# A change to a kernel

A Trainium2 kernel in raw Bass. Each change is traced through the code before it is run; then its result is given, and at the end why.

## The inputs

The reference program's inputs, by name, type and shape:

~~~text
x: float32 [3125, 256]
src: int32 [50000]
dst: int32 [50000]
edge_weight: float32 [50000]
L0_gnn_fc_w: float32 [3, 256, 256]
L0_gnn_fc_b: float32 [3, 256]
L0_gnn_ch_w: float32 [3, 4, 64, 64]
L0_gnn_ch_b: float32 [3, 4, 64]
L0_gnn_mlp_w: float32 [256, 768]
L0_gnn_mlp_b: float32 [256]
L1_gnn_theta_w: float32 [256, 256]
L1_gnn_theta_b: float32 [256]
L1_gnn_phi_w: float32 [256, 256]
L1_gnn_phi_b: float32 [256]
L2_gnn_W: float32 [256, 256]
L2_gnn_a_left: float32 [8, 32]
L2_gnn_a_right: float32 [8, 32]
L3_gnn_thetas: float32 [3, 256, 256]
L3_gnn_phis: float32 [3, 256, 256]
L3_gnn_gammas: float32 [3, 256]
L3_gnn_betas: float32 [3, 256]
~~~

## The kernel

This version passes the check below. Parts that the changes do not touch are left out, as marked.

~~~python
import concourse.bass as bass
from concourse import mybir
from contextlib import ExitStack, contextmanager
F32 = mybir.dt.float32
BF16 = mybir.dt.bfloat16
F16 = mybir.dt.float16
I32 = mybir.dt.int32
ALU = mybir.AluOpType
ACT = mybir.ActivationFunctionType
AX = mybir.AxisListType
ds = bass.ds
P = 128
N = 3125
E = 50000
D = 256
NT = (N + P - 1) // P
NP = NT * P
LAST = N - (NT - 1) * P
GT = 4
NG = -(-E // (P * GT))
SETS = 6
ET = NG * GT
EP = ET * P
CHAIN = ET
# ... lines 25 to 27 left out
HEADS = 8
TW = D + HEADS
RW = D + 2 * HEADS
OB = 4
BT = 2 * GT
# ... lines 33 to 35 left out
LAYERS = 3
NODE_UNROLL = 5
EPS = 1e-5
OOB = 60000.0
class Count:
    def __init__(self, eng, sem):
        self.eng, self.sem, self.n, self.turn, self.per, self.at = eng, sem, 0, 0, 0, 0
    def inc(self, ins):
        self.n += 1
        ins.then_inc(self.sem, 1)
        return ins
    def value(self):
        return self.turn * self.per + self.n if self.per else self.n
    def wait(self):
        self.eng.wait_ge(self.sem, self.value())
    def link(self, ins):
        self.inc(ins)
        self.wait()
# ... lines 54 to 60 left out
        self.turn, self.per, self.n = 0, 0, start + turns * per
def pipelined(total, unroll, eng, *steps, flat=False, head=0):
# ... lines 63 to 79 left out
        self.sem, self.before = sem, 0
# ... lines 81 to 84 left out
class Stage:
    used = []
    def __init__(self, nc, name):
        self.nc, self.name, self.stack, self.sems = nc, name, ExitStack(), []
    def sem(self, name):
        self.sems.append(self.stack.enter_context(self.nc.semaphore(f"{self.name}_{name}")))
        return self.sems[-1]
    def __enter__(self):
        return self
    def block(self):
        block = self.stack.enter_context(self.nc.Block())
        before, Stage.used = Stage.used, sorted(s.num for s in self.sems)
        assert not set(before) & set(Stage.used)
        @block.gpsimd
        def _(eng):
            while before:
                n = 1
                while n < len(before) and before[n] == before[0] + n:
                    n += 1
                eng.sem_clear(range(before[0], before[0] + n))
                del before[:n]
# ... lines 106 to 108 left out
def build(nc, a, out):
    top = ExitStack()
    Stage.used = []
    with top:
        gathered = [Gathered(top.enter_context(nc.semaphore(f"gathered_{k}"))) for k in range(SETS)]
        def sb(name, shape, dt=F32):
            return top.enter_context(nc.sbuf_tensor(name, shape, dt))
        def dram(name, shape, dt=F32):
            return nc.dram_tensor(name, shape, dt).ap()
        def carve(base, *wanted):
            at, made = 0, []
# ... lines 120 to 134 left out
        X = sb("X", [P, NT, D])
        ARENA = sb("ARENA", [P, NT * 3 * RW])
        AGW_BASE = ARENA[:, 0:NT * RW]
        AGW = AGW_BASE.rearrange("p (t d) -> p t d", d=RW)
        AGG = AGW[:, :, 0:D]
        C = ARENA[:, NT * RW:NT * 2 * RW].rearrange("p (t d) -> p t d", d=RW)
        YBASE = ARENA[:, NT * 2 * RW:NT * 3 * RW]
        YW = YBASE[:, :].rearrange("p (t d) -> p t d", d=RW)
        Y = YW[:, :, 0:D]
        WORK = sb("WORK", [P, SETS * GT * TW + OB * GT * RW])
        GBASE, OBASE = WORK[:, 0:SETS * GT * TW], WORK[:, SETS * GT * TW:SETS * GT * TW + OB * GT * RW]
# ... lines 146 to 163 left out
        KJ, LOWROW, ALONE = sb("KJ", [P, 3, NT]), sb("LOWROW", [P, 2, P + 1]), sb("ALONE", [P, 2, NT])
        BROW, onesb = sb("BROW", [P, P + 1]), sb("onesb", [P, P], BF16)
        ident = sb("ident", [P, P])
# ... lines 167 to 169 left out
        before = sb("before", [P, P])
        upto = sb("upto", [P, P])
        iota_b = sb("iota_b", [P, P], BF16)
# ... lines 173 to 175 left out
        TURNED = sb("TURNED", [P, (3 * LAYERS + 3) * 2 * D])
        MW, TH1, DF1, W2, TH3, DF3 = carve(TURNED, ((LAYERS, 2, D), F32), *[((2, D), F32)] * 3, *[((LAYERS, 2, D), F32)] * 2)
# ... lines 178 to 181 left out
        DSTF, WE = sb("DSTF", [P, ET]), sb("WE", [P, ET])
# ... lines 183 to 189 left out
        ROWSUMS = sb("ROWSUMS", [P, 4 * NT])
        MV, RST, NMR = carve(ROWSUMS, ((NT, 2), F32), ((NT,), F32), ((NT,), F32))
        T = dram("table", [NP, D])
# ... lines 193 to 213 left out
        def setup():
            whole, part = E // CHAIN, E % CHAIN
# ... lines 216 to 220 left out
            key_tmp, iota_i, fc, ch, fcb, fcb_wide, hot, added, XT, TMP, spread, iota_pi = carve(
# ... lines 222 to 229 left out
            with Stage(nc, "set") as st:
# ... lines 231 to 239 left out
                block = st.block()
# ... lines 241 to 270 left out
                def _(eng):
# ... lines 272 to 278 left out
                    with nc.allow_non_contiguous_dma("the edge in front of each chain, and a bias across the partitions"):
                        ends = a["dst"][0:whole * CHAIN].rearrange("(p t) -> p t", t=CHAIN)[:, CHAIN - 1:CHAIN]
# ... lines 281 to 317 left out
                def _(eng):
# ... lines 319 to 349 left out
                    def turn(t, slot, _):
                        if t == 0:
                            eng.wait_ge(x_in, 16 * (NT // u + 1))
                            eng.wait_ge(filled, 1)
                        if t >= 3:
                            eng.wait_ge(xt, t - 2)
                        for k in range(2):
                            last = eng.transpose(cols[:, t % 3, k * P:(k + 1) * P], X[:, t, k * P:(k + 1) * P], ident[:, :])
                        last.then_inc(xturned, 1)
# ... lines 359 to 436 left out
                def _(eng):
# ... lines 438 to 462 left out
                    def scale(t, slot, _):
# ... lines 464 to 507 left out
        def numbers_and_weights_beside(st, name):
# ... lines 509 to 514 left out
            dhi, dlo, spread, mlp, th1, ph1, w2, B1b, AV, th3 = carve(
# ... lines 516 to 822 left out
        BS, MV5 = sb("BS", [P, NODE_UNROLL, 6]), sb("MV5", [P, NODE_UNROLL, 2])
# ... lines 824 to 838 left out
        def node_products(name, stage, w1, out1, w2=None, out2=None, gather=None, table=None, table2=None, scatter=None, marks=None,
                          norm=None, crossing=None, keep_turned=False):
            n2 = 0 if w2 is None else w2.shape[2]
            u = NODE_UNROLL
            with Stage(nc, name) as st:
                names = ("staged", "turned", "xt", "made", "moved", "done", "chain", "passed", "stored", "selected", "crossed", "mended",
                         "ends_turned", "carried")
                staged, turned, xt, made, moved, done, chain, passed, stored, selected, crossed, mended, ends_turned, carried = (st.sem(n) for n in names)
# ... lines 847 to 851 left out
                tps = st.stack.enter_context(nc.psum_tensor(f"{name}_t", [P, 2, 512], F32))
                mps = st.stack.enter_context(nc.psum_tensor(f"{name}_m", [P, 4, 512], F32))
                xps = st.stack.enter_context(nc.psum_tensor(f"{name}_x", [P, 2, 512], F32))
                block = st.block()
# ... lines 856 to 876 left out
                def _(eng):
                    eng.sem_inc(done, u)
                    def select(t, slot, _):
                        eng.wait_ge(crossed, t + 1)
                        eng.tensor_scalar(SEL[:, slot, :], iota_b[:, :], KJ[:, crossing, ds(t, 1)], None, ALU.is_equal).then_inc(selected, 1)
# ... lines 882 to 934 left out
                def _(eng):
# ... lines 936 to 950 left out
                    def turn(t, slot, _):
                        eng.wait_ge(staged, t + 1)
                        eng.wait_ge(xt, t + (u - 1))
                        here = R[:, slot, :] if norm is None else X[:, t, :]
                        for k in range(2):
                            last = eng.transpose(tps[:, t % 2, k * P:(k + 1) * P], here[:, k * P:(k + 1) * P], ident[:, :])
                        last.then_inc(turned, 1)
                    def product(t, slot, _):
                        eng.wait_ge(xt, t + (u + 1))
                        eng.wait_ge(done, t + 2)
                        here = C[:, t, 0:D] if keep_turned else XT[:, slot, :]
                        for k in range(2):
                            last = eng.matmul(mps[:, t % 4, 0:D], here[:, k * P:(k + 1) * P], w1[:, k, :],
                                              start=k == 0, stop=k == 1)
                        if n2:
                            for k in range(2):
                                last = eng.matmul(mps[:, t % 4, D:D + n2], here[:, k * P:(k + 1) * P], w2[:, k, :],
                                                  start=k == 0, stop=k == 1)
                        last.then_inc(made, 1)
# ... lines 970 to 972 left out
                def _(eng):
# ... lines 974 to 990 left out
                    def keep(t, slot, _):
                        eng.wait_ge(factors, t * 2 + 2)
                        eng.activation(tile_of(X, t), tile_of(X, t), ACT.Identity,
                                       bias=shift[:, slot:slot + 1], scale=factor[:, slot:slot + 1]).then_inc(staged, 1)
# ... lines 995 to 1001 left out
                    def _(eng):
                        for k in range(NT // u):
                            eng.wait_ge(done, u + (k + 1) * u)
                            for src, dst in tables:
                                eng.dma_start(dst[k * u * P:(k + 1) * u * P, :].rearrange("(t p) d -> p t d", p=P),
                                              src[:, k * u:(k + 1) * u, :]).then_inc(stored, 16)
                        eng.wait_ge(stored, NT // u * 16 * len(tables))
# ... lines 1009 to 1032 left out
        def edge_pass(name, index, ops, mask, weighted, beside=nothing_beside, picks=()):
# ... lines 1034 to 1040 left out
            with Stage(nc, name) as st:
                got = gathered
                stored = [st.sem(f"stored{b}") for b in range(OB // 2)]
                moved, linked = (st.sem(n) for n in ("moved", "linked"))
                if weighted:
                    mv = st.stack.enter_context(nc.psum_tensor(f"{name}_mv", [P, 4, 2 * D], F32))
                if picks:
                    keyed, laid, spread, hots, used = (st.sem(n) for n in ("keyed", "laid", "spread", "hots", "used"))
# ... lines 1049 to 1051 left out
                flat = side.get("flat", True)
                def beside_on(engine, eng):
                    return side[engine](eng) if engine in side else ([], [])
                block = st.block()
                @block.sync
                def _(eng):
                    def store(g, q, turn):
                        if g % 2:
                            eng.wait_ge(linked, g * GT + (GT + 8))
                            pair = O[:, g % OB - 1:g % OB + 1, :, :].rearrange("p g k d -> p (g k) d")
                            eng.dma_start(PRC[:, (g - 1) * GT:(g + 1) * GT, :], pair).then_inc(stored[g % OB // 2], 16)
                    early, late = beside_on("sync", eng)
                    pipelined(NG, U, eng, *early, (store, 0), *late, flat=flat)
                    for b in range(OB // 2):
                        eng.wait_ge(stored[b], 16 * -(-(NG // 2 - b) // (OB // 2)))
                @block.gpsimd
                def _(eng):
                    for g in range(NG):
                        q = g % SETS
                        if g >= SETS and weighted:
                            eng.wait_ge(moved, 2 * (g - SETS + 1))
                        elif g >= SETS:
                            eng.wait_ge(linked, GT * (g - SETS + 1) + 8)
                        for k in range(GT - (g in pick_of)):
                            t = g * GT + k
                            eng.indirect_dma_start(G[:, q * GT + k, 0:D], None, T,
                                                   bass.IndirectOffsetOnAxis(ap=index[:, t:t + 1], axis=0)).then_inc(got[q].sem, 16)
# ... lines 1079 to 1108 left out
                def _(eng):
                    def move(g, q, turn):
                        got[q % SETS].arrived(eng, turn * (U // SETS * GT) + (q // SETS * GT + GT))
                        for h in range(2):
                            eng.wait_ge(linked, g * GT + (2 * h + 2))
                            bank, first = mv[:, 2 * (q % 2) + h, :], q % SETS * GT + 2 * h
                            for k in range(2):
                                last = eng.activation(bank[:, k * D:(k + 1) * D], G[:, first + k, 0:D], ACT.Copy,
                                                      scale=WE[:, ds(g * GT + (2 * h + k), 1)])
                            last.then_inc(moved, 1)
                    early, late = beside_on("scalar", eng)
                    steps = [*early, *([(move, 0)] if weighted else []), *late]
                    if steps:
                        pipelined(NG, U, eng, *steps, flat=flat)
# ... lines 1123 to 1173 left out
        CT = C[:, :, 0:D].rearrange("p t (k n) -> p t k n", k=2)
        BNS, BMV, BF = sb("BNS", [P, 2, 7, 6]), sb("BMV", [P, 2, 2]), sb("BF", [P, 2, 2])
        def batch_norm(name, layer, gather, w1=None, table=None, out_rows=None):
            u = NODE_UNROLL
            SELS, CARRY, HALVES = carve(GBASE, ((u, P), F32), ((D,), F32), ((2, P), F32))
            with Stage(nc, name) as st:
# ... lines 1180 to 1184 left out
                ps = st.stack.enter_context(nc.psum_tensor(f"{name}_ps", [P, 4, 512], F32))
                tps = st.stack.enter_context(nc.psum_tensor(f"{name}_t", [P, 2, 512], F32))
                block = st.block()
                @block.gpsimd
                def _(eng):
                    rows, index = gather
                    for t in range(NT):
                        got[t % u].arrived(eng, t // u)
                        eng.indirect_dma_start(AGG[:, t, :], None, rows,
                                               bass.IndirectOffsetOnAxis(ap=index[:, t:t + 1], axis=0)).then_inc(got[t % u].sem, 16)
                @block.tensor
                def _(eng):
# ... lines 1197 to 1205 left out
                    def turn(t):
                        n = P if t < NT - 1 else LAST
                        eng.wait_ge(mended, t + 1)
                        if t >= 2:
                            eng.wait_ge(evicted, t - 1)
                        for k in range(2):
                            at = slice(k * P, (k + 1) * P)
                            eng.matmul(tps[:, t % 2, at], AGG[0:n, t, at], ident[0:n, :], start=True, stop=False)
                            last = eng.matmul(tps[:, t % 2, at], C[0:n, t, at], ident[0:n, :], start=False, stop=True)
                        last.then_inc(turned, 1)
# ... lines 1216 to 1254 left out
                def _(eng):
                    c = Count(eng, chain)
                    def select(t):
                        if t >= u:
                            eng.wait_ge(crossed, t - u + 1)
                        eng.tensor_scalar(SELS[:, t % u, :], iota_b[:, :], KJ[:, 2, t:t + 1], None, ALU.is_equal).then_inc(selected, 1)
# ... lines 1261 to 1309 left out
                    def factors_of(k):
                        at = slice(k * u, (k + 1) * u)
                        eng.wait_ge(rooted_rows, k + 1)
                        c.link(eng.reciprocal(RST[:, at], RST[:, at]))
                        c.link(eng.scalar_tensor_tensor(NMR[:, at], MV[:, at, 0], -1.0, RST[:, at], ALU.mult, ALU.mult))
                        eng.sem_inc(scaled_rows, 1)
# ... lines 1316 to 1321 left out
                def _(eng):
                    for k in range(NT // u):
                        if w1 is not None:
                            eng.wait_ge(moved, (k + 1) * u)
                            eng.dma_start(table[k * u * P:(k + 1) * u * P, :].rearrange("(t p) d -> p t d", p=P),
                                          AGG[:, k * u:(k + 1) * u, :]).then_inc(stored, 16)
                            continue
                        rows = slice(k * u, min((k + 1) * u, NT - 1))
                        eng.wait_ge(done, (k + 1) * u)
                        eng.dma_start(out_rows[rows.start * P:rows.stop * P, :].rearrange("(t p) d -> p t d", p=P), X[:, rows, :]).then_inc(stored, 16)
                    if w1 is None:
                        eng.dma_start(out_rows[(NT - 1) * P:N, :], X[0:LAST, NT - 1, :]).then_inc(stored, 16)
                    eng.wait_ge(stored, (NT // u + (w1 is None)) * 16)
            for g in got:
                g.close(u)
        def nothing_else(eng, t, slot, ps, done):
            eng.sem_inc(done, 1)
        def all_beside(*parts):
            def beside(st, name):
# ... lines 1341 to 1346 left out
                ends = {k: side[k] for side in sides for k in side if k.endswith("_end")}
                return dict({engine: steps_on(engine) for engine in ("vector", "tensor", "scalar", "sync")}, **ends)
            return beside
        def own_term_beside(w, bias=None):
            def beside(st, name):
                made, moved = st.sem("own_made"), st.sem("own_moved")
                own = st.stack.enter_context(nc.psum_tensor(f"{name}_own", [P, 2, 512], F32))
                def on_tensor(eng):
                    def multiply(g, q, turn):
                        if g < NT:
                            if g >= 2:
                                eng.wait_ge(moved, g - 1)
# ... lines 1359 to 1362 left out
                            last.then_inc(made, 1)
                    return [], [(multiply, 0)]
                def on_scalar(eng):
                    def move(g, q, turn):
                        if g < NT:
                            eng.wait_ge(made, g + 1)
                            eng.activation(C[:, g, 0:D], own[:, g % 2, 0:D], ACT.Copy).then_inc(moved, 1)
# ... lines 1370 to 1372 left out
        def copy_to(dst):
            def out1(eng, t, slot, ps):
                return eng.activation(tile_of(dst, t), ps, ACT.Copy)
            return out1
        def flow_l0():
            for l in range(LAYERS):
# ... lines 1379 to 1383 left out
                else:
                    def out1(eng, t, slot, ps):
                        return eng.activation(TMP[:, slot, :], ps, ACT.Copy)
                    def out2(eng, t, slot, ps, done):
                        eng.tensor_tensor(tile_of(X, t), TMP[:, slot, :], tile_of(X, t), ALU.add).then_inc(done, 1)
                    node_products("n3", stage_gcn(l), MW[:, l], out1, None, out2, gather=(PR, end_sum), crossing=0)
        def flow_l1():
            def add_bias(eng, t):
                return eng.tensor_tensor(tile_of(X, t), tile_of(X, t), MB[:, :], ALU.add)
            node_products("n4", None, DF1, copy_to(AGG), None, nothing_else, table=(AGG, T), norm=(add_bias,), marks=(first_src, flag_src),
                          keep_turned=True)
            edge_pass("e3", SRCI, (ALU.add, ALU.max), LOWE, False, all_beside(order_beside, own_term_beside(TH1, B1)))
        def attention_pass():
            W1, W2_ = BT + 1, BT + 2
            raw = YBASE[:, 0:ET * HEADS]
            HW = HEADS * W2_
            ER, WL, WM, EM, run, zed, lrelu, score, prob, DEN, low_by, same_by, scaled_row, first_i, er_first = carve(
                AGW_BASE, ((ET + 2, HEADS), F32), ((NB, W2_), F32), ((NB, W2_), F32), ((2, 2, HW), F32), ((HW,), F32),
                ((2, HW), F32), ((2, HW), F32), ((2, HW), F32), ((2, HW), F32), ((2, HW), F32), ((2, HW + 1), F32), ((2, HW), F32),
                ((D,), F32), ((1,), I32), ((HEADS,), F32))
            def heads(v):
                return v.rearrange("p (h t) -> p h t", h=HEADS)
            U = SETS
            with Stage(nc, "att") as st:
                got = gathered
                stored = [st.sem(f"stored{b}") for b in range(OB)]
                names = ("raw_in", "first", "er_in", "flags_in", "masks", "packed", "chain", "scored", "expd", "dens", "rowed", "weighed", "linked",
                         "dens_in", "rescaled", "made")
                (raw_in, first, er_in, flags_in, masks, packed, chain, scored, expd, dens, rowed, weighed, linked,
                 dens_in, rescaled, made) = (st.sem(n) for n in names)
                pp = st.stack.enter_context(nc.psum_tensor("att_p", [P, 2, 512], F32))
                gp = st.stack.enter_context(nc.psum_tensor("att_g", [P, 4, 2, D], F32))
                block = st.block()
                @block.sync
                def _(eng):
                    eng.dma_start(raw, ERE.rearrange("(p c) h -> p (c h)", p=P)).then_inc(raw_in, 16)
                    eng.wait_ge(masks, 1)
                    eng.dma_start(LOWE[:, :], flag_src.rearrange("(p c) o -> p (c o)", p=P)).then_inc(flags_in, 16)
                    def store(b, q, turn):
                        eng.wait_ge(rowed, b + 1)
                        for h in range(2):
                            eng.wait_ge(linked, b * BT + (h + 1) * GT)
                            eng.dma_start(PAC[:, ds(b * BT + h * GT, GT), :], OA[:, q % 2, h * GT:(h + 1) * GT, :]).then_inc(stored[q % 2 * 2 + h], 16)
                    pipelined(NB, U, eng, (store, 0), flat=True)
                    for k in range(OB):
                        eng.wait_ge(stored[k], 16 * -(-(NG - k) // OB))
                @block.gpsimd
                def _(eng):
                    eng.wait_ge(first, 1)
                    eng.indirect_dma_start(er_first, None, ERT, bass.IndirectOffsetOnAxis(ap=first_i, axis=0)).then_inc(er_in, 16)
                    for g in range(NG):
                        q = g % SETS
                        if g >= SETS:
                            eng.wait_ge(weighed, g - SETS + 1)
                        for k in range(GT):
                            t = g * GT + k
                            eng.indirect_dma_start(G[:, q * GT + k, :], None, T2,
                                                   bass.IndirectOffsetOnAxis(ap=SRCI[:, t:t + 1], axis=0)).then_inc(got[q].sem, 16)
                @block.scalar
                def _(eng):
                    def pack(b, q, turn):
                        if isinstance(b, int) and b == 0:
                            eng.wait_ge(masks, 12)
                        if not isinstance(b, int) or b >= 2:
                            eng.wait_ge(scored, b - 1)
                            eng.wait_ge(dens, b - 1)
                        for window, by in ((WL, low_by[:, q % 2, 0:HW]), (WM, same_by[:, q % 2, :])):
                            eng.activation(heads(by), window[:, ds(b, 1), :].broadcast_to([P, HEADS, W2_]), ACT.Copy)
                        for h in range(2):
                            s = (2 * q + h) % SETS
                            got[s].arrived(eng, turn * (2 * GT) + (2 * q + h) // SETS * GT + GT)
                        rows = G[:, 2 * q % SETS * GT:2 * q % SETS * GT + BT, D:TW]
                        eng.activation(heads(EM[:, q % 2, 0])[:, :, 1:W1], rows.rearrange("p t h -> p h t"), ACT.Copy).then_inc(packed, 1)
                    def exps(b, q, turn):
                        eng.wait_ge(scored, b + 1)
                        if not isinstance(b, int) or b >= 2:
                            eng.wait_ge(weighed, b * 2 - 2)
                        eng.activation(pp[:, q % 2, 0:HW], score[:, q % 2], ACT.Exp).then_inc(expd, 1)
                        if not isinstance(b, int) or b >= 2:
                            eng.wait_ge(dens, b - 1)
                        eng.activation(prob[:, q % 2], score[:, q % 2], ACT.Exp).then_inc(expd, 1)
                    def rows_of_block(b, q, turn):
                        eng.wait_ge(dens, b + 1)
                        if not isinstance(b, int) or b >= 2:
                            for h in range(2):
                                eng.wait_ge(stored[q % 2 * 2 + h], turn * (U // 2 * 16) + q // 2 * 16)
                        eng.activation(OA[:, q % 2, :, D:TW], heads(DEN[:, q % 2])[:, :, 1:W1].rearrange("p h t -> p t h"), ACT.Copy)
                        eng.activation(OA[:, q % 2, :, TW:RW], heads(EM[:, q % 2, 1])[:, :, 1:W1].rearrange("p h t -> p t h"), ACT.Copy).then_inc(rowed, 1)
                    pipelined(NB, U, eng, (pack, 1), (exps, 1), (rows_of_block, 0), flat=True)
                @block.vector
                def _(eng):
# ... lines 1475 to 1491 left out
                    for h in range(HEADS):
                        c.inc(eng.tensor_tensor_scan(ER[:, 1:ET + 1, h], NST[:, :], raw.rearrange("p (t h) -> p t h", h=HEADS)[:, :, h],
                                                     er_first[:, h:h + 1], ALU.mult, ALU.add))
                    c.wait()
                    def soft(b, q, turn):
                        i = q % 2
                        if not (isinstance(b, int) and b == 0):
                            eng.tensor_copy(heads(EM[:, i, 0])[:, :, 0:1], heads(EM[:, 1 - i, 1])[:, :, BT:W1]).then_inc(chain, 1)
                            eng.wait_ge(chain, b * 5)
                        eng.wait_ge(packed, b + 1)
                        eng.tensor_tensor_scan(run, low_by[:, i, 0:HW], EM[:, i, 0], LOW, ALU.add, ALU.max).then_inc(chain, 1)
                        if not isinstance(b, int) or b >= 2:
                            eng.wait_ge(rowed, b - 1)
                        eng.wait_ge(chain, b * 5 + 1)
                        rev = slice(None, None, -1)
                        eng.tensor_tensor_scan(EM[:, i, 1, rev], low_by[:, i, 1:HW + 1][:, rev], run[:, rev],
                                               LOW, ALU.add, ALU.max).then_inc(chain, 1)
                        eng.wait_ge(chain, b * 5 + 2)
                        er = ER[:, ds(b * BT, W2_), :].rearrange("p t h -> p h t").unsqueeze(1).broadcast_to([P, 2, HEADS, W2_])
                        eng.tensor_tensor(zed.rearrange("p k (h t) -> p k h t", h=HEADS), EM[:, i].rearrange("p k (h t) -> p k h t", h=HEADS),
                                          er, ALU.add).then_inc(chain, 1)
                        eng.wait_ge(chain, b * 5 + 3)
                        eng.scalar_tensor_tensor(lrelu, zed, 0.2, zed, ALU.mult, ALU.max).then_inc(chain, 1)
                        eng.wait_ge(chain, b * 5 + 4)
                        if not isinstance(b, int) or b >= 2:
                            eng.wait_ge(expd, b * 2 - 2)
                        eng.tensor_tensor(score[:, i], lrelu[:, 0], lrelu[:, 1], ALU.subtract).then_inc(scored, 1)
                    def gather_up(b, q, turn):
                        i = q % 2
                        at_start = isinstance(b, int) and b == 0
                        eng.wait_ge(expd, b * 2 + 2)
                        p = heads(pp[:, i, 0:HW])
                        eng.tensor_tensor(heads(prob[:, i])[:, :, 0:1], heads(prob[:, i])[:, :, 0:1], heads(DEN[:, 1 - i])[:, :, BT:W1], ALU.mult).then_inc(dens_in, 1)
                        if not at_start:
                            eng.wait_ge(linked, b * BT)
                            eng.tensor_tensor(scaled_row.rearrange("p (h c) -> p h c", h=HEADS),
                                              OA[:, 1 - i, BT - 1, 0:D].rearrange("p (h c) -> p h c", h=HEADS),
                                              p[:, :, 0:1].broadcast_to([P, HEADS, D // HEADS]), ALU.mult).then_inc(rescaled, 1)
# ... lines 1530 to 1533 left out
                        for h in range(2):
                            if h == 0 and not at_start:
                                eng.wait_ge(linked, b * BT)
                            for k in range(2):
                                s = (2 * q + h) % SETS * GT + 2 * k
                                rows = G[:, s:s + 2, 0:D].rearrange("p t (h c) -> p t h c", h=HEADS)
                                w = p[:, :, 1 + h * GT + 2 * k:1 + h * GT + 2 * k + 2].rearrange("p h t -> p t h")
                                last = eng.tensor_tensor(gp[:, 2 * h + k].rearrange("p t (h c) -> p t h c", h=HEADS), rows,
                                                         w.unsqueeze(3).broadcast_to([P, 2, HEADS, D // HEADS]), ALU.mult)
                                last.then_inc(made, 1)
                            eng.wait_ge(made, b * 4 + (h + 1) * 2)
                            eng.sem_inc(weighed, 1)
                            if not isinstance(b, int) or b >= 2:
                                eng.wait_ge(stored[i * 2 + h], turn * (U // 2 * 16) + q // 2 * 16)
                            for k in range(GT):
                                t = h * GT + k
                                here = gp[:, 2 * h + k // 2, k % 2, :]
                                if at_start and t == 0:
                                    eng.tensor_copy(OA[:, i, t, 0:D], here).then_inc(linked, 1)
                                    continue
                                if t == 0:
                                    eng.wait_ge(rescaled, b)
                                else:
                                    eng.wait_ge(linked, b * BT + t)
                                eng.scalar_tensor_tensor(OA[:, i, t, 0:D], OA[:, i, t - 1, 0:D] if t else scaled_row,
                                                         NST[:, ds(b * BT + t, 1)], here, ALU.mult, ALU.add).then_inc(linked, 1)
                    pipelined(NB, U, eng, (soft, 1), (gather_up, 0), flat=True)
                    eng.wait_ge(flags_in, 16)
# ... lines 1562 to 1611 stand in the diff
                    eng.wait_ge(turned, 1)
                    eng.tensor_tensor_scan(S8[H8, 0, :], LOWROW[H8, 0, 0:P], t8[H8, 0:P], LOW, ALU.add, ALU.max).then_inc(maxed, 1)
                    eng.wait_ge(maxed, 1)
# ... lines 1615 to 1621 stand in the diff
                    eng.wait_ge(weights, 2)
# ... lines 1623 to 1676 stand in the diff
            def out2(eng, t, slot, ps, done):
                eng.tensor_copy(tile_of(C[:, :, D:RW], t), ps[:, D:D + 2 * HEADS]).then_inc(done, 1)
            def own_term(eng, t):
                return eng.tensor_tensor(tile_of(AGG, t), tile_of(C[:, :, 0:D], t), tile_of(AGG, t), ALU.add)
            def positive(eng, t):
                return eng.scalar_tensor_tensor(tile_of(X, t), tile_of(AGG, t), 0.0, tile_of(X, t), ALU.max, ALU.add)
# ... lines 1683 to 1692 stand in the diff
                    batch_norm(f"bn{l}", l, (PR, end_src), w1=TH3[:, l + 1], table=T)
                else:
                    batch_norm(f"bn{l}", l, (PR, end_src), out_rows=out)
        setup()
        flow_l0()
        flow_l1()
        flow_l2()
        flow_l3()
INPUTS = ["x", "src", "dst", "edge_weight",
          "L0_gnn_fc_w", "L0_gnn_fc_b", "L0_gnn_ch_w", "L0_gnn_ch_b", "L0_gnn_mlp_w", "L0_gnn_mlp_b",
          "L1_gnn_theta_w", "L1_gnn_theta_b", "L1_gnn_phi_w", "L1_gnn_phi_b",
          "L2_gnn_W", "L2_gnn_a_left", "L2_gnn_a_right",
          "L3_gnn_thetas", "L3_gnn_phis", "L3_gnn_gammas", "L3_gnn_betas"]
def kernel(**inputs):
    import numpy as np
    import concourse.bacc as bacc
    from concourse.bass_utils import run_bass_kernel_spmd
    nc = bacc.Bacc("TRN2", target_bir_lowering=False, num_devices=1)
    arrays, a = {}, {}
    for name in INPUTS:
        v = np.ascontiguousarray(inputs[name])
        arrays[f"in_{name}"] = v
        a[name] = nc.dram_tensor(f"in_{name}", v.shape, mybir.dt.from_np(v.dtype), kind="ExternalInput").ap()
    out = nc.dram_tensor("out_0", (N, D), F32, kind="ExternalOutput").ap()
# ... lines 1717 to 1719 left out
~~~

## The check

Each version is built for the chip and then run in the instruction-level simulator with its race detector on. The run must end, and the outputs must be finite and agree with the reference within bounds. A version can fail by a data race, a semaphore race, a deadlock, NaN or inf, wrong values, a read of memory that it has not written, or a refusal by the build. The simulator fills memory that was never written with NaN and refuses most reads of bytes that still belong to an earlier tile.

## Change 1, to the kernel above

~~~diff
--- before.py
+++ after.py
@@ -1562,50 +1562,104 @@
                     c.link(eng.tensor_scalar(LOWE[:, :], LOWE[:, :], LOW, None, ALU.mult))
             for q in range(SETS):
                 got[q].close(GT * ((NG - q + SETS - 1) // SETS))
-        def attention_combine():
+        def attention_nodes(w1, table):
             u = NODE_UNROLL
+            ONE = 4 * u
             with Stage(nc, "comb") as st:
-                names = ("chain", "expd", "scored", "turned", "back", "maxed", "weights", "weighted", "selected", "crossed", "filled")
-                chain, expd, scored, turned, back, maxed, weights, weighted, selected, crossed, filled = (st.sem(n) for n in names)
-                m4, z_, l_, e_, den, S8, zc, ends, SELS = carve(
-                    GBASE, ((4, NT, HEADS), F32), ((4, NT, HEADS), F32), ((4, NT, HEADS), F32), ((4, NT, HEADS), F32), ((2, NT, HEADS), F32),
-                    ((2, P), F32), ((4, HEADS), F32), ((RW,), F32), ((4, 2, P), F32))
+                names = ("chain", "expd", "scored", "turned", "back", "maxed", "weights", "weighted", "selected", "crossed", "filled",
+                         "weighed", "pooled", "spread", "rooted_rows", "scaled_rows", "staged", "xturned", "xt", "made", "moved", "moved_last",
+                         "stored")
+                (chain, expd, scored, turned, back, maxed, weights, weighted, selected, crossed, filled,
+                 weighed, pooled, spread, rooted_rows, scaled_rows, staged, xturned, xt, made, moved, moved_last,
+                 stored) = (st.sem(n) for n in names)
+                RING = 13
+                z_, l_, top_, e_, den, S8, zc, ends, SELS = carve(
+                    GBASE, ((3, NT, HEADS), F32), ((3, NT, HEADS), F32), ((NT, HEADS), F32), ((3, NT, HEADS), F32), ((2, NT, HEADS), F32),
+                    ((2, P), F32), ((4, HEADS), F32), ((RW,), F32), ((RING, 2, P), F32))
                 er_end = AGW_BASE[:, ET * HEADS:(ET + 1) * HEADS]
                 H8 = slice(0, HEADS)
                 rev = slice(None, None, -1)
                 t8 = st.stack.enter_context(nc.psum_tensor("comb_8", [P, 512], F32))
-                tk = st.stack.enter_context(nc.psum_tensor("comb_k", [P, 512], F32))
-                across = st.stack.enter_context(nc.psum_tensor("comb_x", [P, 4, 512], F32))
+                across = st.stack.enter_context(nc.psum_tensor("comb_x", [P, 3, 512], F32))
+                tps = st.stack.enter_context(nc.psum_tensor("comb_t", [P, 2, 512], F32))
+                mps = st.stack.enter_context(nc.psum_tensor("comb_m", [P, 2, 512], F32))
+                tk = t8[:, P:P + HEADS]
                 block = st.block()
+                def chunk(k):
+                    return slice(k * u, k * u + u)
+                def by_head(part, k):
+                    return part[:, chunk(k), 0:D].rearrange("p t (h d) -> p t h d", h=HEADS)
+                def share(n, k):
+                    return e_[:, n, chunk(k)].unsqueeze(3).broadcast_to([P, u, HEADS, D // HEADS])
                 @block.gpsimd
                 def _(eng):
                     for t in range(NT):
                         got = gathered[t // u]
                         eng.indirect_dma_start(YW[:, t, :], None, PA, bass.IndirectOffsetOnAxis(ap=end_sum[:, t:t + 1], axis=0)).then_inc(got.sem, 16)
+                    for k in range(NT // u):
+                        eng.wait_ge(weighed, k + 1)
+                        eng.tensor_tensor(by_head(C, k), by_head(C, k), share(2, k), ALU.mult).then_inc(pooled, 1)
+                        eng.wait_ge(pooled, 2 * k + 1)
+                        eng.tensor_tensor(X[:, chunk(k), :], X[:, chunk(k), :], C[:, chunk(k), 0:D], ALU.add).then_inc(pooled, 1)
                 @block.tensor
                 def _(eng):
                     eng.transpose(t8[H8, 0:P], ENDS_A[:, TW:RW], ident[:, :]).then_inc(turned, 1)
                     eng.wait_ge(maxed, 2)
-                    eng.transpose(tk[:, 0:HEADS], S8[H8, 1, :], ident[H8, H8]).then_inc(back, 1)
+                    eng.transpose(tk, S8[H8, 1, :], ident[H8, H8]).then_inc(back, 1)
                     eng.wait_ge(weighted, 3)
                     for t in range(NT):
-                        eng.wait_ge(selected, t * 2 + 2)
-                        if t >= 4:
-                            eng.wait_ge(filled, t * 2 - 6)
-                        eng.matmul(across[:, t % 4, 0:TW], SELS[:, t % 4, 0, :], ends[:, 0:TW], start=True, stop=True)
-                        eng.matmul(across[:, t % 4, TW:RW], SELS[:, t % 4, 1, :], ends[:, TW:RW], start=True, stop=True).then_inc(crossed, 1)
+                        eng.wait_ge(selected, t + 1)
+                        if t >= 3:
+                            eng.wait_ge(filled, t * 2 - 4)
+                        eng.matmul(across[:, t % 3, 0:TW], SELS[:, t % RING, 0, :], ends[:, 0:TW], start=True, stop=True)
+                        eng.matmul(across[:, t % 3, TW:RW], SELS[:, t % RING, 1, :], ends[:, TW:RW], start=True, stop=True).then_inc(crossed, 1)
+                    def turn(t, slot, _):
+                        eng.wait_ge(staged, t + 1)
+                        if t >= 2:
+                            eng.wait_ge(xt, t - 1)
+                        for k in range(2):
+                            last = eng.transpose(tps[:, t % 2, k * P:(k + 1) * P], X[:, t, k * P:(k + 1) * P], ident[:, :])
+                        last.then_inc(xturned, 1)
+                    def product(t, slot, _):
+                        eng.wait_ge(xt, t + 1)
+                        if t - 2 >= ONE:
+                            eng.wait_ge(moved_last, t - 1 - ONE)
+                        elif t >= 2:
+                            eng.wait_ge(moved, t - 1)
+                        for k in range(2):
+                            last = eng.matmul(mps[:, t % 2, 0:D], CT[:, t, k, :], w1[:, k, :], start=k == 0, stop=k == 1)
+                        last.then_inc(made, 1)
+                    pipelined(NT, u, eng, (turn, 1), (product, 0), flat=True)
                 @block.scalar
                 def _(eng):
                     eng.wait_ge(weights, 1)
                     eng.activation(zc[:, 3], zc[:, 2], ACT.Exp).then_inc(weights, 1)
                     for t in range(NT):
                         eng.wait_ge(crossed, t + 1)
-                        eng.activation(AGW[:, t, 0:TW], across[:, t % 4, 0:TW], ACT.Copy).then_inc(filled, 1)
-                        eng.activation(AGW[:, t, TW:RW], across[:, t % 4, TW:RW], ACT.Identity, bias=ALONE[:, 0, t:t + 1]).then_inc(filled, 1)
+                        eng.activation(AGW[:, t, 0:TW], across[:, t % 3, 0:TW], ACT.Copy).then_inc(filled, 1)
+                        eng.activation(AGW[:, t, TW:RW], across[:, t % 3, TW:RW], ACT.Identity, bias=ALONE[:, 0, t:t + 1]).then_inc(filled, 1)
                     for k in range(NT // u):
-                        T = slice(k * u, k * u + u)
                         eng.wait_ge(scored, k + 1)
-                        eng.activation(e_[:, 0:3, T], z_[:, 0:3, T], ACT.Exp).then_inc(expd, 1)
+                        eng.activation(e_[:, :, chunk(k)], z_[:, :, chunk(k)], ACT.Exp).then_inc(expd, 1)
+                    def square_roots(k):
+                        eng.wait_ge(spread, k + 1)
+                        eng.activation(RST[:, chunk(k)], RST[:, chunk(k)], ACT.Sqrt).then_inc(rooted_rows, 1)
+                    def evict(t):
+                        eng.wait_ge(made, t + 1)
+                        eng.activation(AGG[:, t, :], mps[:, t % 2, 0:D], ACT.Copy).then_inc(moved, 1)
+                    square_roots(0)
+                    square_roots(1)
+                    for k in range(NT // u):
+                        eng.wait_ge(scaled_rows, k + 1)
+                        for t in range(k * u, (k + 1) * u):
+                            eng.activation(X[:, t, :], X[:, t, :], ACT.Identity, bias=NMR[:, t:t + 1], scale=RST[:, t:t + 1]).then_inc(staged, 1)
+                        for t in range(k * u, (k + 1) * u):
+                            eng.wait_ge(xturned, t + 1)
+                            eng.activation(C[:, t, 0:D], tps[:, t % 2, 0:D], ACT.Copy).then_inc(xt, 1)
+                            if 0 < t <= ONE:
+                                evict(t - 1)
+                        if k + 2 < NT // u:
+                            square_roots(k + 2)
                 @block.vector
                 def _(eng):
                     c = Count(eng, chain)
@@ -1615,7 +1669,7 @@
                     eng.tensor_tensor_scan(S8[H8, 1, rev], LOWROW[H8, 0, 1:P + 1][:, rev], S8[H8, 0, rev], LOW, ALU.add, ALU.max).then_inc(maxed, 1)
                     eng.wait_ge(back, 1)
                     c.inc(eng.tensor_tensor(zc[:, 0], ENDS_A[:, TW:RW], er_end, ALU.add))
-                    c.link(eng.tensor_tensor(zc[:, 1], tk[:, 0:HEADS], er_end, ALU.add))
+                    c.link(eng.tensor_tensor(zc[:, 1], tk, er_end, ALU.add))
                     c.link(eng.scalar_tensor_tensor(zc[:, 2:4], zc[:, 0:2], 0.2, zc[:, 0:2], ALU.mult, ALU.max))
                     c.link(eng.tensor_tensor(zc[:, 2], zc[:, 2], zc[:, 3], ALU.subtract))
                     eng.sem_inc(weights, 1)
@@ -1623,54 +1677,89 @@
                     eng.tensor_tensor(ends[:, 0:D].rearrange("p (h d) -> p h d", h=HEADS), ENDS_A[:, 0:D].rearrange("p (h d) -> p h d", h=HEADS),
                                       zc[:, 3].unsqueeze(2).broadcast_to([P, HEADS, D // HEADS]), ALU.mult).then_inc(weighted, 1)
                     eng.tensor_tensor(ends[:, D:TW], ENDS_A[:, D:TW], zc[:, 3], ALU.mult).then_inc(weighted, 1)
-                    eng.tensor_copy(ends[:, TW:RW], tk[:, 0:HEADS]).then_inc(weighted, 1)
+                    eng.tensor_copy(ends[:, TW:RW], tk).then_inc(weighted, 1)
                     def select(t):
-                        if t >= 4:
-                            eng.wait_ge(crossed, t - 3)
-                        for k in range(2):
-                            eng.tensor_scalar(SELS[:, t % 4, k, :], iota_b[:, :], KJ[:, k, t:t + 1], None, ALU.is_equal).then_inc(selected, 1)
-                    for t in range(NT):
-                        select(t)
+                        if t >= RING:
+                            eng.wait_ge(crossed, t - RING + 1)
+                        eng.tensor_tensor(SELS[:, t % RING], iota_b[:, :].unsqueeze(1).broadcast_to([P, 2, P]),
+                                          KJ[:, 0:2, t:t + 1].broadcast_to([P, 2, P]), ALU.is_equal).then_inc(selected, 1)
                     def scores(k):
-                        T = slice(k * u, k * u + u)
+                        T = chunk(k)
                         er = C[:, T, TW:RW]
                         gathered[k].arrived(eng, u)
                         eng.wait_ge(filled, (k + 1) * u * 2)
-                        c.inc(eng.tensor_copy(m4[:, 0, T], YW[:, T, TW:RW]))
-                        c.inc(eng.tensor_copy(m4[:, 1, T], AGW[:, T, TW:RW]))
-                        c.link(eng.tensor_copy(m4[:, 2, T], C[:, T, D:TW]))
-                        c.link(eng.tensor_tensor(m4[:, 3, T], m4[:, 0, T], m4[:, 1, T], ALU.max))
-                        c.link(eng.tensor_tensor(m4[:, 3, T], m4[:, 3, T], m4[:, 2, T], ALU.max))
-                        for n in range(4):
-                            c.inc(eng.tensor_tensor(z_[:, n, T], m4[:, n, T], er, ALU.add))
-                        c.wait()
+                        c.inc(eng.tensor_tensor(z_[:, 0, T], YW[:, T, TW:RW], er, ALU.add))
+                        c.inc(eng.tensor_tensor(z_[:, 1, T], AGW[:, T, TW:RW], er, ALU.add))
+                        c.link(eng.tensor_tensor(z_[:, 2, T], C[:, T, D:TW], er, ALU.add))
                         c.link(eng.scalar_tensor_tensor(l_[:, :, T], z_[:, :, T], 0.2, z_[:, :, T], ALU.mult, ALU.max))
-                        for n in range(3):
-                            c.inc(eng.tensor_tensor(z_[:, n, T], l_[:, n, T], l_[:, 3, T], ALU.subtract))
-                        c.wait()
+                        c.link(eng.tensor_tensor(top_[:, T], l_[:, 0, T], l_[:, 1, T], ALU.max))
+                        c.link(eng.tensor_tensor(top_[:, T], top_[:, T], l_[:, 2, T], ALU.max))
+                        c.link(eng.tensor_tensor(z_[:, :, T], l_[:, :, T], top_[:, T].unsqueeze(1).broadcast_to([P, 3, u, HEADS]), ALU.subtract))
                         eng.sem_inc(scored, 1)
-                    def weigh(k):
-                        T = slice(k * u, k * u + u)
+                    def shares(k):
+                        T = chunk(k)
                         eng.wait_ge(expd, k + 1)
                         c.inc(eng.tensor_tensor(l_[:, 0, T], e_[:, 0, T], YW[:, T, D:TW], ALU.mult))
                         c.link(eng.tensor_tensor(l_[:, 1, T], e_[:, 1, T], AGW[:, T, D:TW], ALU.mult))
-                        c.link(eng.tensor_tensor(den[:, 0, T], l_[:, 0, T], l_[:, 1, T], ALU.add))
+                        c.link(eng.scalar_tensor_tensor(den[:, 0, T], l_[:, 0, T], 1e-16, l_[:, 1, T], ALU.add, ALU.add))
                         c.link(eng.tensor_tensor(den[:, 0, T], den[:, 0, T], e_[:, 2, T], ALU.add))
-                        c.link(eng.tensor_scalar(den[:, 0, T], den[:, 0, T], 1e-16, None, ALU.add))
                         c.link(eng.reciprocal(den[:, 1, T], den[:, 0, T]))
-                        for n in range(3):
-                            c.inc(eng.tensor_tensor(e_[:, n, T], e_[:, n, T], den[:, 1, T], ALU.mult))
+                        c.link(eng.tensor_tensor(e_[:, :, T], e_[:, :, T], den[:, 1, T].unsqueeze(1).broadcast_to([P, 3, u, HEADS]), ALU.mult))
+                        eng.sem_inc(weighed, 1)
+                    def join(k):
+                        T = chunk(k)
+                        c.inc(eng.tensor_tensor(by_head(YW, k), by_head(YW, k), share(0, k), ALU.mult))
+                        c.link(eng.tensor_tensor(by_head(AGW, k), by_head(AGW, k), share(1, k), ALU.mult))
+                        c.link(eng.tensor_tensor(YW[:, T, 0:D], YW[:, T, 0:D], AGW[:, T, 0:D], ALU.add))
+                        eng.wait_ge(pooled, 2 * k + 2)
+                        c.link(eng.tensor_tensor(X[:, T, :], X[:, T, :], YW[:, T, 0:D], ALU.add))
+                        for j in range(u):
+                            c.inc(eng.bn_stats(BS[:, j, :], X[:, k * u + j, :]))
                         c.wait()
-                        parts = (YW, AGW, C)
-                        for n, part in enumerate(parts):
-                            v = part[:, T, 0:D].rearrange("p t (h d) -> p t h d", h=HEADS)
-                            c.inc(eng.tensor_tensor(v, v, e_[:, n, T].unsqueeze(3).broadcast_to([P, u, HEADS, D // HEADS]), ALU.mult))
-                        for part in parts:
-                            c.wait()
-                            c.inc(eng.tensor_tensor(X[:, T, :], X[:, T, :], part[:, T, 0:D], ALU.add))
+                        for j in range(u):
+                            c.inc(eng.bn_aggr(MV[:, k * u + j, :], BS[:, j, :]))
+                        c.wait()
+                        c.link(eng.tensor_scalar(RST[:, T], MV[:, T, 1], EPS, None, ALU.add))
+                        eng.sem_inc(spread, 1)
+                    def factors_of(k):
+                        T = chunk(k)
+                        eng.wait_ge(rooted_rows, k + 1)
+                        c.link(eng.reciprocal(RST[:, T], RST[:, T]))
+                        c.link(eng.scalar_tensor_tensor(NMR[:, T], MV[:, T, 0], -1.0, RST[:, T], ALU.mult, ALU.mult))
+                        eng.sem_inc(scaled_rows, 1)
+                    for t in range(RING):
+                        select(t)
+                    scores(0)
+                    for t in range(RING, NT):
+                        select(t)
+                    shares(0)
+                    join(0)
+                    scores(1)
+                    shares(1)
+                    join(1)
+                    for k in range(2, NT // u):
+                        scores(k)
+                    shares(2)
+                    factors_of(0)
+                    factors_of(1)
+                    for k in range(2, NT // u):
+                        join(k)
+                        if k + 1 < NT // u:
+                            shares(k + 1)
+                        factors_of(k)
+                    for t in range(ONE, NT):
+                        eng.wait_ge(made, t + 1)
+                        eng.tensor_copy(AGG[:, t, :], mps[:, t % 2, 0:D]).then_inc(moved_last, 1)
+                @block.sync
+                def _(eng):
                     for k in range(NT // u):
-                        scores(k)
-                        weigh(k)
+                        if k * u < ONE:
+                            eng.wait_ge(moved, (k + 1) * u)
+                        else:
+                            eng.wait_ge(moved_last, u)
+                        eng.dma_start(table[k * u * P:(k + 1) * u * P, :].rearrange("(t p) d -> p t d", p=P),
+                                      AGG[:, k * u:(k + 1) * u, :]).then_inc(stored, 16)
+                    eng.wait_ge(stored, NT // u * 16)
             for k in range(NT // u):
                 gathered[k].close(u)
         def flow_l2():
@@ -1683,10 +1772,9 @@
             node_products("n5", None, W2, copy_to(C[:, :, 0:D]), WA, out2, table=(C[:, :, 0:TW], T2), table2=(C[:, :, TW:RW], ERT),
                           scatter=(C[:, :, TW:RW], ERE, first_dst), gather=(PR, end_max), norm=(own_term, positive), crossing=1)
             attention_pass()
-            attention_combine()
+            attention_nodes(TH3[:, 0], T)
         PICKS = [g for g in range(NG) if g * 28 // NG != (g - 1) * 28 // NG]
         def flow_l3():
-            node_products("n6", None, TH3[:, 0], copy_to(AGG), None, nothing_else, table=(AGG, T), norm=(), keep_turned=True)
             for l in range(LAYERS):
                 edge_pass(f"e{5 + l}", BYSRC, (ALU.add, ALU.max), LOWE, False, own_term_beside(DF3[:, l]), picks=PICKS)
                 if l < LAYERS - 1:
~~~

### Trace

1. Hunks in order.
 - `attention_combine` becomes `attention_nodes(w1, table)` with `ONE = 20` and 23 semaphores. GBASE is re-carved, and PSUM becomes t8 1 bank, across 3, tps 2, mps 2. `tk` moves into t8's bank.
 - gpsimd gains two multiply/add operations per chunk, on C and X.
 - tensor gains `turn`/`product`, with `across` at modulo 3 and SELS at modulo 13.
 - scalar gains square roots, normalisation and evictions.
 - vector takes `tk` as an operand, a one-instruction `select`, `scores`/`shares`/`join`/`factors_of`, and the last five evictions.
 - sync stores AGG to `table`.
 - `flow_l2` passes `TH3[:, 0], T`, and n6 is removed from `flow_l3`.

2. Space. GBASE holds 6*4*264 = 6336 floats a partition. The new carve is 600+600+200+600+400+256+32+272+3328 = 6288, so it fits with 48 floats spare. PSUM totals 1+3+2+2 = 8 banks, exactly all of them. Semaphores are 23 plus six gathered, under the 256 on the core, of which some are reserved. The numbering behind `assert not set(before) & set(Stage.used)` is decided in omitted lines.

3. Can sharing t8's bank with `tk` collide? PE writes t8 (`turned`) and the vector scans it (`maxed` 1, then 2). PE waits `maxed, 2` before writing `tk`. The vector waits `back, 1` before reading it. PE's next write anywhere waits `weighted, 3`, and goes to another bank. The Trainium skill's PSUM page says a transpose's start flag clears bits and not data, and t8's old columns are not read again. Closed by `eng.wait_ge(maxed, 2)`.

4. Selection ring. `select(t)` now increments `selected` once, and PE waits t+1. At t = 13 slot 0 is reused after `crossed` 1, when tile 0's two matmuls are done; at t = 24 the wait is 12, for tile 11 in slot 11. `across` at t = 3 waits `filled` 2, and at t = 24 it waits 44 = tiles 0..21; tile 21 is the earlier user of bank 0. Operand shapes: iota `[P,1,P]` and KJ `[P,2,1]` both broadcast to `[P,2,P]`, matching `SELS[:, slot]`. Both inputs start at partition 0, so the different-quadrant hazard is absent.

5. Does issuing `scores(0)` before selects 13..24 deadlock? It needs `filled` 10, hence selects 0..4, already issued. Selects 13..24 then need `crossed` up to 12, which come from the first 13 selects. ACT completes all 25 fills before its first chunk exp. `shares(0)` needs `expd` 1, and it stands after all 25 selects. No cycle.

6. Arithmetic. Leaky ReLU with slope 0.2 is monotone, so the maximum taken after it equals the old maximum taken before it. `top_` is joined from l_ 0, 1 and 2, each step linked. `(l0 + 1e-16) + l1`, then e_2, keeps the old denominator. Each pair of `inc` plus `link` waits for the full count.

7. gpsimd. For k = 0, `weighed` 1 follows the linked multiply of `e_`. C is scaled, `pooled` reaches 1 and is waited for, then X is added and `pooled` is 2. For k = 4 the values are 9 and 10. Operands are SBUF only. C's columns 0:D are disjoint from `scores`' D:RW. `join(k)` waits `2*k+2` before adding YW into X. ACT's later overwrite of C in chunk k follows `scaled_rows` k+1, which the vector raises after `join(k)`. Closed by `eng.wait_ge(pooled, 2 * k + 2)`.

8. Vector against ACT. After `scores(0)`, `shares(0)`, `join(0)`, `scores(1)`, `shares(1)`, `join(1)` and scores 2..4, all of `scored` 5 is given. ACT ends its five exps and runs square roots 0 and 1, with `spread` 1 and 2 already given. `shares(2)` has `expd` 3, then factors 0 and 1 proceed. For k = 2, `join` needs `weighed` 3, present. `factors_of(2)` needs `rooted_rows` 3, which ACT gives at the end of its chunk 0; that chunk needs `scaled_rows` 1 and PE, and its closing square root needs `spread` 3 from `join(2)`. Square root 3 needs `join(3)`, after `factors_of(2)`. Square root 4 in chunk 2 needs `join(4)`, after `factors_of(3)`, whose root came in chunk 1. The chain advances.

9. PE against ACT. `pipelined` is in omitted lines; its flat use with `if g % 2` in `edge_pass` shows Python integers. At t = 1 ACT raises `xt` 2, then `evict(0)` waits `made` 1. Product 0 needs `xt` 1, and whether turn 1 precedes or follows it, turn 1 has already finished. At t = 5, staged 6..10 come before `evict(4)`, so product 4 behind turn 5 is not blocked. Turn t waits `xt` t-1, covering tps's two banks. Does the switch of evicting engine break mps? Products 20 and 21 wait `moved` 19 and 20, and ACT evicts 0..19, because t = 20 still calls `evict(19)`. Products 22..24 wait `moved_last` 1..3. No bank has two readers or a write during a read.

10. AGG reuse. Evictions overwrite AGW columns 0:D of chunk k after `made`, hence after `join(k)` read them. er_end occupies floats 3136..3143, inside tile 11 of AGW. Its readers are linked before `weighted`, and fill 11 comes after that. Sync stores at `moved` 5, 10, 15, 20 and `moved_last` 5, then waits 80. All 25 tiles are written before the next stage gathers T.

11. New reads and the removed stage. MV, RST and BS are written in `join` and NMR in `factors_of` before use, with `c.wait()` between `bn_stats`, `bn_aggr` and the next reuse of BS. Each semaphore from `weighed` on has one incrementing engine. n6 left normalised X, turned X in C and the product in T; all three are reproduced. n6's own waits served only its own buffers. TH3 was already needed by n6 with no preparation between, so its writer precedes. The local `T = chunk(k)` lives only in inner functions, so `table` stays the DRAM tensor.

12. Weighing. No fault was found. The riskiest access is ACT's write of turned X into C while gpsimd still works on C. It is closed by `eng.wait_ge(pooled, 2 * k + 2)` followed by `scaled_rows`. The remaining doubt is in the omitted `pipelined` and semaphore numbering. The forecast is that the version passes.

Verdict before the run: it passes the check (chance of passing: 83 in 100).

### Result

The version passed the check.

## Why change 1 passed

A near version deadlocked:

~~~text
DeadlockException: Deadlock detected!
simulate(): machine quiescent with 21 timeline(s) still parked — deadlock:
  core 0 I-31131: parked on SemWait { wait: SyncWait { sync_type: semaphore, id: 144, ant_name: Some("comb_weighed"), wait_mode: sem_ge_imm, wait_value: Some(5), wait_reg: None }, receive_overhead_ns: 35 }
  core 0 I-31270: parked on SemWait { wait: SyncWait { sync_type: semaphore, id: 139, ant_name: Some("comb_staged"), wait_mode: sem_ge_imm, wait_value: Some(6), wait_reg: None }, receive_overhead_ns: 12 }
[cut]
~~~

From that version to this one:

~~~diff
--- before.py
+++ after.py
@@ -1657,8 +1657,6 @@
                             eng.wait_ge(xturned, t + 1)
                             eng.activation(C[:, t, 0:D], tps[:, t % 2, 0:D], ACT.Copy).then_inc(xt, 1)
-                            if k * u < t and t <= ONE:
+                            if 0 < t <= ONE:
                                 evict(t - 1)
-                        if k * u < ONE:
-                            evict((k + 1) * u - 1)
                         if k + 2 < NT // u:
                             square_roots(k + 2)
~~~

The easiest break is the order of ACT's evictions against PE's one-tile lookahead. PE runs `pipelined(NT, u, eng, (turn, 1), (product, 0), flat=True)`. Its body is left out, but the message fits `turn(t+1)` being issued before `product(t)`. So `product(4)` sits behind `turn(5)`, which waits `staged` 6.

In this version `if 0 < t <= ONE:` places `evict(4)` at t = 5, in chunk 1. By then ACT has issued all five normalisations of that chunk, and `xturned` 6 and `xt` 6 have been reached. `turn(5)` is therefore over, and `product(4)` can raise `made` to 5.

The near version skipped the eviction on a chunk's first tile (`k * u < t`) and ran `evict((k + 1) * u - 1)` at the chunk's end. There `evict(4)` waited `made` 5 before ACT issued the normalisation that raises `staged` to 6. I-31270, parked on `comb_staged` at 6, is PE in `turn(5)`. ACT's `made` wait is likely in the cut part. `square_roots(2)` came after the blocked eviction, so the vector engine likely never got that root. `weighed` stayed at 4, which leaves gpsimd (I-31131) parked at 5.

The rule comes from the code and the message: each engine's waits stand in program order.

On a chip. No chip run of this version is shown, and a pass in the simulator leaves that open.

The trace in hindsight. Step 9 decided it, with "At t = 5, staged 6..10 come before evict(4)": it names the very crossing on which the near version deadlocks. Step 9 leaned on the left-out body of `pipelined`, a doubt that step 12 admits. The near run's wait on `comb_staged` at 6 fits the lookahead of one tile, and the pass settles that no cycle was met. Step 12 called ACT's write into C the riskiest access; `pooled` followed by `scaled_rows` does close it, but the near run points to the place of `evict` at a chunk boundary. The pass also removes step 2's doubt about the left-out semaphore numbering.

To carry over. When a change interleaves evictions with staging on one engine while a matmul queue looks one tile ahead, check the last tile of each chunk: its eviction must stand after the staging of the next tile, which the lookahead waits for.
